# Cross-attention output regrouped to the reference's head-major reshape, and the later layers put back

A Trainium2 kernel in Tile, reviewed for correctness before it was run.

## The reference

~~~python
import numpy as np
import jax
import jax.numpy as jnp
def _softmax(x, axis=-1):
    return jax.nn.softmax(x, axis=axis)
def _gelu(x):
    return jax.nn.gelu(x, approximate=True)
def _silu(x):
    return jax.nn.silu(x)
def _sigmoid(x):
    return jax.nn.sigmoid(x)
def _layernorm(x, axis=-1, eps=1e-05):
    m = jnp.mean(x, axis=axis, keepdims=True)
    v = jnp.var(x, axis=axis, keepdims=True)
    return (x - m) / jnp.sqrt(v + eps)
def _scatter_add(tgt, idx, src, axis=0):
    return tgt.at[idx].add(src)
def _segment_sum(src, seg, n):
    return jax.ops.segment_sum(src, seg, n)
kernel_name = 'mk_perceiver_d1_seqx_r4_095fae'
def setup_inputs(seed: int=0):
    np.random.seed(seed)
    _w = jnp.asarray
    def _rec_inputs():
        import jax
        import jax.numpy as jnp
        _rk = jax.random.key(seed)
        x = -0.0002928 + 1 * jax.random.normal(jax.random.fold_in(_rk, 1), (4, 256, 256), jnp.float32)
        _lenS = 256 - jax.random.randint(jax.random.fold_in(_rk, 7), (4,), 0, max(1, 256 // 4) + 1, jnp.int32)
        _lenS2 = 4096 - jax.random.randint(jax.random.fold_in(_rk, 8), (4,), 0, max(1, 4096 // 4) + 1, jnp.int32)
        _ctx_1024P = jax.random.normal(jax.random.fold_in(_rk, 11), (4, 16, 256), jnp.float32)
        _ctx_1024c = jax.random.dirichlet(jax.random.fold_in(_rk, 511), 0.3 * jnp.ones((16,), jnp.float32), (4, 4096))
        _ctx_1024t = jnp.einsum('bsk,bkd->bsd', _ctx_1024c, _ctx_1024P)
        _ctx_1024t = _ctx_1024t * jax.lax.rsqrt(jnp.mean(jnp.square(_ctx_1024t)) + 1e-12) * 0.953939
        ctx_1024 = -1.39393e-06 + 0.999914 * (_ctx_1024t + 0.3 * jax.random.normal(jax.random.fold_in(_rk, 611), (4, 4096, 256), jnp.float32))
        return (x, ctx_1024)
    x, ctx_1024 = _rec_inputs()
    def _L0_xattn_setup():
        import jax, jax.numpy as jnp
        import numpy as np
        D_MODEL = 256
        N_HEADS = 16
        D_HEAD = D_MODEL // N_HEADS
        key = jax.random.key(seed)
        ks = jax.random.split(key, 11)
        B, T = (2, 512)
        s = 1.0 / np.sqrt(D_MODEL)
        return {'query': jax.random.normal(ks[0], (B, T, D_MODEL), dtype=jnp.float32), 'key': jax.random.normal(ks[1], (B, T, D_MODEL), dtype=jnp.float32), 'value': jax.random.normal(ks[2], (B, T, D_MODEL), dtype=jnp.float32), 'Wq': jax.random.normal(ks[3], (D_MODEL, D_MODEL), dtype=jnp.float32) * s, 'bq': jnp.zeros((D_MODEL,), dtype=jnp.float32), 'Wk': jax.random.normal(ks[4], (D_MODEL, D_MODEL), dtype=jnp.float32) * s, 'bk': jnp.zeros((D_MODEL,), dtype=jnp.float32), 'Wv': jax.random.normal(ks[5], (D_MODEL, D_MODEL), dtype=jnp.float32) * s, 'bv': jnp.zeros((D_MODEL,), dtype=jnp.float32), 'Wh': jax.random.normal(ks[6], (D_MODEL, D_MODEL), dtype=jnp.float32) * s, 'bh': jnp.zeros((D_MODEL,), dtype=jnp.float32)}
    _L0_xattn_all = _L0_xattn_setup()
    _L0_xattn_in = {k: v for k, v in _L0_xattn_all.items() if k in ('Wq', 'bq', 'Wk', 'bk', 'Wv', 'bv', 'Wh', 'bh')}
    del _L0_xattn_all
    def _L0_attn_setup():
        import jax, jax.numpy as jnp
        import numpy as np
        EMBED = 256
        HEADS = 16
        HD = EMBED // HEADS
        M = 32
        R = 2
        EPS = 1e-06
        C_CONST = 2.0 + EPS
        CHUNK = 128
        def _features(x, omega, quad_nodes, quad_weights):
            B, H, T, D = x.shape
            xn = x / jnp.maximum(jnp.linalg.norm(x, axis=-1, keepdims=True), 1e-12)
            proj = jnp.einsum('bhtd,rhdm->rbhtm', xn, omega)
            s = quad_nodes[:, None, None, None, None]
            sqrt_2s = jnp.sqrt(2.0 * jnp.maximum(s, 0.0))
            arg = jnp.clip(proj * sqrt_2s - s, -20.0, 20.0)
            feat = jnp.exp(arg) / np.sqrt(M).astype(np.float32)
            feat = feat * jnp.sqrt(jnp.maximum(quad_weights, 0.0))[:, None, None, None, None]
            return jnp.transpose(feat, (1, 2, 3, 0, 4)).reshape(B, H, T, R * M)
        key = jax.random.key(seed)
        ks = jax.random.split(key, 4)
        B, T = (2, 512)
        x = jax.random.normal(ks[0], (B, T, EMBED), jnp.float32)
        Wqkv = jax.random.normal(ks[1], (EMBED, 3 * EMBED), jnp.float32) * 0.02
        bqkv = jnp.zeros((3 * EMBED,), jnp.float32)
        Wout = jax.random.normal(ks[2], (EMBED, EMBED), jnp.float32) * 0.02
        bout = jnp.zeros((EMBED,), jnp.float32)
        omega = jax.random.normal(ks[3], (R, HEADS, HD, M), jnp.float32)
        nodes, weights = np.polynomial.laguerre.laggauss(R)
        quad_nodes = jnp.asarray(nodes / C_CONST, jnp.float32)
        quad_weights = jnp.asarray(weights * (C_CONST / 4.0), jnp.float32)
        return {'x': x, 'Wqkv': Wqkv, 'bqkv': bqkv, 'Wout': Wout, 'bout': bout, 'omega': omega, 'quad_nodes': quad_nodes, 'quad_weights': quad_weights}
    _L0_attn_all = _L0_attn_setup()
    _L0_attn_in = {k: v for k, v in _L0_attn_all.items() if k in ('Wqkv', 'bqkv', 'Wout', 'bout', 'omega', 'quad_nodes', 'quad_weights')}
    del _L0_attn_all
    def _L0_ffn_setup():
        import jax, jax.numpy as jnp
        import numpy as np
        DIM = 256
        HIDDEN = 768
        SCALE = 1.0 / 127.0
        def _dequant(w_int, dtype):
            return w_int.astype(dtype) * jnp.asarray(SCALE, dtype)
        key = jax.random.key(seed)
        k_x, k_g, k_u, k_d = jax.random.split(key, 4)
        x = jax.random.normal(k_x, (4, 512, DIM), dtype=jnp.float32)
        w_gate = jax.random.randint(k_g, (HIDDEN, DIM), -127, 128, dtype=jnp.int32)
        w_up = jax.random.randint(k_u, (HIDDEN, DIM), -127, 128, dtype=jnp.int32)
        w_down = jax.random.randint(k_d, (DIM, HIDDEN), -127, 128, dtype=jnp.int32)
        return {'x': x, 'w_gate': w_gate, 'w_up': w_up, 'w_down': w_down}
    _L0_ffn_all = _L0_ffn_setup()
    _L0_ffn_in = {k: v for k, v in _L0_ffn_all.items() if k in ('w_gate', 'w_up', 'w_down')}
    del _L0_ffn_all
    return {'x': x, 'ctx_1024': ctx_1024, 'L0_xattn_Wq': _L0_xattn_in['Wq'], 'L0_xattn_bq': _L0_xattn_in['bq'], 'L0_xattn_Wk': _L0_xattn_in['Wk'], 'L0_xattn_bk': _L0_xattn_in['bk'], 'L0_xattn_Wv': _L0_xattn_in['Wv'], 'L0_xattn_bv': _L0_xattn_in['bv'], 'L0_xattn_Wh': _L0_xattn_in['Wh'], 'L0_xattn_bh': _L0_xattn_in['bh'], 'L0_attn_Wqkv': _L0_attn_in['Wqkv'], 'L0_attn_bqkv': _L0_attn_in['bqkv'], 'L0_attn_Wout': _L0_attn_in['Wout'], 'L0_attn_bout': _L0_attn_in['bout'], 'L0_attn_omega': _L0_attn_in['omega'], 'L0_attn_quad_nodes': _L0_attn_in['quad_nodes'], 'L0_attn_quad_weights': _L0_attn_in['quad_weights'], 'L0_ffn_w_gate': _L0_ffn_in['w_gate'], 'L0_ffn_w_up': _L0_ffn_in['w_up'], 'L0_ffn_w_down': _L0_ffn_in['w_down']}
def reference(x, ctx_1024, L0_xattn_Wq, L0_xattn_bq, L0_xattn_Wk, L0_xattn_bk, L0_xattn_Wv, L0_xattn_bv, L0_xattn_Wh, L0_xattn_bh, L0_attn_Wqkv, L0_attn_bqkv, L0_attn_Wout, L0_attn_bout, L0_attn_omega, L0_attn_quad_nodes, L0_attn_quad_weights, L0_ffn_w_gate, L0_ffn_w_up, L0_ffn_w_down):
    import jax
    import jax.numpy as jnp
    def _L0_xattn_ref(query, key, value, Wq, bq, Wk, bk, Wv, bv, Wh, bh):
        import jax, jax.numpy as jnp
        import numpy as np
        D_MODEL = 256
        N_HEADS = 16
        D_HEAD = D_MODEL // N_HEADS
        B, T_src, _ = query.shape
        T_dst = key.shape[1]
        Q = query @ Wq.T + bq
        K = key @ Wk.T + bk
        V = value @ Wv.T + bv
        Q = Q.reshape(B, T_src, N_HEADS, D_HEAD).transpose(0, 2, 1, 3)
        K = K.reshape(B, T_dst, N_HEADS, D_HEAD).transpose(0, 2, 1, 3)
        V = V.reshape(B, T_dst, N_HEADS, D_HEAD).transpose(0, 2, 1, 3)
        dot = jnp.einsum('bhsd,bhtd->bhst', Q, K) / np.sqrt(D_HEAD)
        scores = jax.nn.softmax(dot, axis=-1)
        out = jnp.einsum('bhst,bhtd->bhsd', scores, V)
        out = out.reshape(B, T_src, D_MODEL)
        return out @ Wh.T + bh
    def _L0_attn_ref(x, Wqkv, bqkv, Wout, bout, omega, quad_nodes, quad_weights):
        import jax, jax.numpy as jnp
        import numpy as np
        EMBED = 256
        HEADS = 16
        HD = EMBED // HEADS
        M = 32
        R = 2
        EPS = 1e-06
        C_CONST = 2.0 + EPS
        CHUNK = 128
        def _features(x, omega, quad_nodes, quad_weights):
            B, H, T, D = x.shape
            xn = x / jnp.maximum(jnp.linalg.norm(x, axis=-1, keepdims=True), 1e-12)
            proj = jnp.einsum('bhtd,rhdm->rbhtm', xn, omega)
            s = quad_nodes[:, None, None, None, None]
            sqrt_2s = jnp.sqrt(2.0 * jnp.maximum(s, 0.0))
            arg = jnp.clip(proj * sqrt_2s - s, -20.0, 20.0)
            feat = jnp.exp(arg) / np.sqrt(M).astype(np.float32)
            feat = feat * jnp.sqrt(jnp.maximum(quad_weights, 0.0))[:, None, None, None, None]
            return jnp.transpose(feat, (1, 2, 3, 0, 4)).reshape(B, H, T, R * M)
        B, T, C = x.shape
        qkv = x @ Wqkv + bqkv
        q, k, v = jnp.split(qkv, 3, axis=-1)
        resh = lambda t: t.reshape(B, T, HEADS, HD).transpose(0, 2, 1, 3)
        q, k, v = (resh(q), resh(k), resh(v))
        qf = _features(q, omega, quad_nodes, quad_weights)
        kf = _features(k, omega, quad_nodes, quad_weights)
        Fd = R * M
        nc = T // CHUNK
        to_chunks = lambda t, last: t.reshape(B, HEADS, nc, CHUNK, last).transpose(2, 0, 1, 3, 4)
        qc = to_chunks(qf, Fd)
        kc = to_chunks(kf, Fd)
        vc = to_chunks(v, HD)
        def step(carry, inp):
            kv_state, k_state = carry
            q_ch, k_ch, v_ch = inp
            kv_prod = jnp.einsum('bhtf,bhtd->bhtfd', k_ch, v_ch)
            kv_cur = jnp.cumsum(kv_prod, axis=2) + kv_state[:, :, None]
            k_cur = jnp.cumsum(k_ch, axis=2) + k_state[:, :, None]
            ctx = jnp.einsum('bhtf,bhtfd->bhtd', q_ch, kv_cur)
            den = jnp.maximum(jnp.einsum('bhtf,bhtf->bht', q_ch, k_cur), 1e-06)
            out_ch = ctx / den[..., None]
            return ((kv_cur[:, :, -1], k_cur[:, :, -1]), out_ch)
        init = (jnp.zeros((B, HEADS, Fd, HD), jnp.float32), jnp.zeros((B, HEADS, Fd), jnp.float32))
        _, outs = jax.lax.scan(step, init, (qc, kc, vc))
        out = outs.transpose(1, 2, 0, 3, 4).reshape(B, HEADS, T, HD)
        out = out.transpose(0, 2, 1, 3).reshape(B, T, C)
        return out @ Wout + bout
    def _L0_ffn_ref(x, w_gate, w_up, w_down):
        import jax, jax.numpy as jnp
        import numpy as np
        DIM = 256
        HIDDEN = 768
        SCALE = 1.0 / 127.0
        def _dequant(w_int, dtype):
            return w_int.astype(dtype) * jnp.asarray(SCALE, dtype)
        wg = _dequant(w_gate, x.dtype)
        wu = _dequant(w_up, x.dtype)
        wd = _dequant(w_down, x.dtype)
        gate = jnp.einsum('bsd,hd->bsh', x, wg)
        up = jnp.einsum('bsd,hd->bsh', x, wu)
        h = jax.nn.silu(gate) * up
        return jnp.einsum('bsh,dh->bsd', h, wd)
    x = x + _L0_xattn_ref(_layernorm(x, axis=-1), ctx_1024, ctx_1024, L0_xattn_Wq, L0_xattn_bq, L0_xattn_Wk, L0_xattn_bk, L0_xattn_Wv, L0_xattn_bv, L0_xattn_Wh, L0_xattn_bh)
    x = x + _L0_attn_ref(_layernorm(x, axis=-1), L0_attn_Wqkv, L0_attn_bqkv, L0_attn_Wout, L0_attn_bout, L0_attn_omega, L0_attn_quad_nodes, L0_attn_quad_weights)
    x = x + _L0_ffn_ref(_layernorm(x, axis=-1), L0_ffn_w_gate, L0_ffn_w_up, L0_ffn_w_down)
    return x
~~~

## The kernel before

This version gave wrong values:

~~~text
output 0 (4, 256, 256): relative error 1.000e+00 (under 2e-2 is asked for); farthest at (1, 44, 151): 0.29251986742019653 for 4711.93701171875
~~~

~~~python
from contextlib import ExitStack
import numpy as np
import concourse.bass as bass
import concourse.tile as tile
from concourse import mybir
from concourse._compat import with_exitstack
from concourse.masks import make_identity
F32 = mybir.dt.float32
AF = mybir.ActivationFunctionType
ALU = mybir.AluOpType
AX = mybir.AxisListType
PSUM = bass.MemoryType.PSUM
P = 128
B, T, D = 4, 256, 256
S = 4096
H, HD = 16, 16
KC = D // P
NT = B * T // P
NQ = H // 4
CH = 512
NCH = S // CH
KT = CH // P
VW = H * (HD + 1) + 16
R, M = 2, 32
F = R * M
HID = 768
NH = HID // P
LN_EPS = 1e-5
@with_exitstack
def perceiver_layer(
    ctx: ExitStack, tc: tile.TileContext,
    x, ctxT, wqP, bqP, wkP, bkP, wvP, bvP, whT, bh,
    wqkv, bqkv, wout, bout, omega, nodes, weights, w_gate, w_up, w_down,
    out,
):
    nc = tc.nc
    const = ctx.enter_context(tc.tile_pool(name="const", bufs=1))
    def load(src, shape, name, dtype=F32, queue=None, pool=const):
        t = pool.tile(shape, dtype, tag=name, name=name)
        (queue or nc.scalar).dma_start(out=t, in_=src)
        return t
    xr = const.tile([P, NT, D], F32, tag="xr", name="xr")
    for t in range(NT):
        nc.scalar.dma_start(out=xr[:, t, :], in_=x[t * P : (t + 1) * P, :])
    wq_sb = load(wqP, [P, KC, NQ * P], "wq_sb")
    bq_sb = load(bqP, [P, NQ], "bq_sb")
    wk_sb = load(wkP, [P, KC, NQ * P], "wk_sb")
    bk_sb = load(bkP, [P, NQ], "bk_sb")
    wv_sb = load(wvP, [P, KC, VW], "wv_sb")
    bv_sb = load(bvP.partition_broadcast(P), [P, VW], "bv_sb")
    wh_sb = load(whT, [P, KC, D], "wh_sb")
    bh_sb = load(bh.partition_broadcast(P), [P, D], "bh_sb")
    ident = const.tile([P, P], F32, tag="ident", name="ident")
    make_identity(nc, ident)
    eps = const.tile([P, 1], F32, tag="eps", name="eps")
    nc.gpsimd.memset(eps, LN_EPS)
    def layernorm(z, tiles, pool):
        n = len(tiles)
        mv = pool.tile([P, n, 2], F32, tag="ln_mv", name="ln_mv")
        for i, t in enumerate(tiles):
            st = pool.tile([P, 6], F32, tag="ln_st", name="ln_st")
            nc.vector.bn_stats(st, xr[:, t, :])
            nc.vector.bn_aggr(mv[:, i, :], st)
        rs = pool.tile([P, n], F32, tag="ln_rs", name="ln_rs")
        nc.scalar.activation(rs, mv[:, :, 1], AF.Sqrt, bias=eps)
        nc.vector.reciprocal(rs, rs)
        for i, t in enumerate(tiles):
            nc.vector.tensor_scalar(
                z[:, t, :], xr[:, t, :], mv[:, i, 0:1], rs[:, i : i + 1], ALU.subtract, ALU.mult
            )
    def transposed(dst, src, psum, tag):
        n = src.shape[1] // P
        ps = psum.tile([P, n, P], F32, tag=tag, name="tr")
        for k in range(n):
            nc.tensor.transpose(ps[:, k, :], src[:, k * P : (k + 1) * P], ident)
        nc.scalar.copy(dst, ps)
    cross_attention(tc, xr, ctxT, wq_sb, bq_sb, wk_sb, bk_sb, wv_sb, bv_sb, wh_sb, bh_sb,
                    ident, layernorm, transposed)
    for t in range(NT):
        nc.sync.dma_start(out=out[t * P : (t + 1) * P, :], in_=xr[:, t, :])
    return
    late = ctx.enter_context(tc.tile_pool(name="late", bufs=1))
    wqkv_sb = load(wqkv, [P, KC, 3 * D], "wqkv_sb", queue=nc.sync, pool=late)
    bqkv_sb = load(bqkv.partition_broadcast(P), [P, 3 * D], "bqkv_sb", queue=nc.sync, pool=late)
    om_sb = load(omega, [P, 2, P], "om_sb", queue=nc.sync, pool=late)
    nod = load(nodes, [P, 1], "nod", queue=nc.sync, pool=late)
    wei = load(weights, [P, 1], "wei", queue=nc.sync, pool=late)
    wout_sb = load(wout, [P, KC, D], "wout_sb", queue=nc.sync, pool=late)
    bout_sb = load(bout.partition_broadcast(P), [P, D], "bout_sb", queue=nc.sync, pool=late)
    ints = [
        load(src, shape, name, mybir.dt.int32, nc.sync, late)
        for src, shape, name in (
            (w_gate, [P, KC, HID], "wg_i"), (w_up, [P, KC, HID], "wu_i"), (w_down, [P, NH, D], "wd_i"))
    ]
    work = ctx.enter_context(tc.tile_pool(name="work", bufs=2))
    sq2s = late.tile([P, 1], F32, tag="sq2s", name="sq2s")
    nc.vector.tensor_scalar(sq2s, nod, 0.0, 2.0, ALU.max, ALU.mult)
    nc.scalar.activation(sq2s, sq2s, AF.Sqrt)
    fac = late.tile([P, 1], F32, tag="fac", name="fac")
    nc.vector.tensor_scalar(fac, wei, 0.0, 1.0 / M, ALU.max, ALU.mult)
    mask = late.tile([P, 3, P], F32, tag="mask", name="mask")
    nc.gpsimd.memset(mask, 1.0)
    for i in (0, 2):
        nc.gpsimd.affine_select(
            out=mask[:, i, :], in_=mask[:, i, :], compare_op=ALU.is_ge, fill=0.0, base=0,
            pattern=[[1, P]], channel_multiplier=-1,
        )
    z = late.tile([P, NT, D], F32, tag="z", name="z")
    zT = late.tile([P, KC, B * T], F32, tag="zT", name="zT")
    qkT = late.tile([P, 4, B * T], F32, tag="qkT", name="qkT")
    va = late.tile([P, NT, H, HD + 1], F32, tag="va", name="va")
    nc.gpsimd.memset(va[:, :, :, HD : HD + 1], 1.0)
    qk = late.tile([P, NT, 2 * D], F32, tag="qk", name="qk")
    nrm = late.tile([P, NT, 2 * H], F32, tag="nrm", name="nrm")
    att = late.tile([P, NT, D], F32, tag="att", name="att")
    with tc.tile_pool(name="ps_q", bufs=2, space=PSUM) as ps_q:
        layernorm(z, range(NT), work)
        for t in range(NT):
            ts = slice(t * P, (t + 1) * P)
            transposed(zT[:, :, ts], z[:, t, :], ps_q, "tr")
            pqk = ps_q.tile([P, 2 * D], F32, tag="pqk", name="pqk")
            pv = ps_q.tile([P, D], F32, tag="pv", name="pv")
            for ps, cols in ((pqk, slice(0, 2 * D)), (pv, slice(2 * D, 3 * D))):
                for k in range(KC):
                    nc.tensor.matmul(
                        ps, lhsT=zT[:, k, ts], rhs=wqkv_sb[:, k, cols], start=k == 0, stop=k == KC - 1
                    )
            nc.vector.tensor_tensor(qk[:, t, :], pqk, bqkv_sb[:, : 2 * D], ALU.add)
            nc.vector.tensor_tensor(
                va[:, t, :, :HD], pv.rearrange("p (h d) -> p h d", d=HD),
                bqkv_sb[:, 2 * D :].rearrange("p (h d) -> p h d", d=HD), ALU.add,
            )
            sq = work.tile([P, 2 * D], F32, tag="sq", name="sq")
            nc.gpsimd.tensor_tensor(sq, qk[:, t, :], qk[:, t, :], ALU.mult)
            nc.vector.tensor_reduce(nrm[:, t, :], sq.rearrange("p (h d) -> p h d", d=HD), AX.X, ALU.add)
        nc.scalar.activation(nrm, nrm, AF.Sqrt)
        nc.vector.tensor_scalar(nrm, nrm, 1e-12, None, ALU.max)
        nc.vector.reciprocal(nrm, nrm)
        for t in range(NT):
            qkn = work.tile([P, 2 * D], F32, tag="qkn", name="qkn")
            nc.vector.tensor_tensor(
                qkn.rearrange("p (h d) -> p h d", d=HD),
                qk[:, t, :].rearrange("p (h d) -> p h d", d=HD),
                nrm[:, t, :].unsqueeze(2).to_broadcast([P, 2 * H, HD]), ALU.mult,
            )
            transposed(qkT[:, :, t * P : (t + 1) * P], qkn, ps_q, "tr")
    with tc.tile_pool(name="ps_f", bufs=4, space=PSUM) as ps_f, \
            tc.tile_pool(name="ps_a", bufs=2, space=PSUM) as ps_a, \
            tc.tile_pool(name="ps_o", bufs=2, space=PSUM) as ps_o:
        def features(pair):
            rows = slice(32 * (pair % 4), 32 * (pair % 4) + 32)
            got = []
            for s in range(2):
                f = work.tile([P, B * T], F32, tag=f"f{s}", name=f"f{s}")
                for c in range(B * T // 512):
                    cs = slice(c * 512, (c + 1) * 512)
                    ps = ps_f.tile([P, 512], F32, tag="pf", name="pf")
                    nc.tensor.matmul(
                        ps, lhsT=om_sb[rows, pair // 4, :], rhs=qkT[rows, 2 * s + pair // 4, cs],
                        start=True, stop=True,
                    )
                    nc.vector.tensor_scalar(f[:, cs], ps, sq2s, nod, ALU.mult, ALU.subtract)
                nc.gpsimd.tensor_scalar(f, f, 20.0, -20.0, ALU.min, ALU.max)
                nc.scalar.activation(f, f, AF.Exp)
                if s == 1:
                    nc.vector.tensor_scalar(f, f, fac, None, ALU.mult)
                got.append(f)
            return got
        def attend(pair, qf, kf):
            po = ps_o.tile([P, NT, 2, HD + 1], F32, tag="po", name="po")
            for b in range(B):
                ats = []
                for j in range(2):
                    rows = slice(64 * j, 64 * j + 64)
                    t0 = b * T
                    pa = ps_a.tile([P, 3, P], F32, tag="pa", name="pa")
                    nc.tensor.matmul(
                        pa[:, 0:2, :], lhsT=kf[rows, t0 : t0 + P], rhs=qf[rows, t0 : t0 + T],
                        start=True, stop=True,
                    )
                    nc.tensor.matmul(
                        pa[:, 2, :], lhsT=kf[rows, t0 + P : t0 + T], rhs=qf[rows, t0 + P : t0 + T],
                        start=True, stop=True,
                    )
                    at = work.tile([P, 3, P], F32, tag="at", name="at", bufs=4)
                    nc.vector.tensor_tensor(at, pa, mask, ALU.mult)
                    ats.append(at)
                for j, at in enumerate(ats):
                    h = 2 * pair + j
                    nc.tensor.matmul(
                        po[:, 2 * b, j, :], lhsT=at[:, 0, :], rhs=va[:, 2 * b, h, :], start=True, stop=True
                    )
                    for i in range(2):
                        nc.tensor.matmul(
                            po[:, 2 * b + 1, j, :], lhsT=at[:, 1 + i, :], rhs=va[:, 2 * b + i, h, :],
                            start=i == 0, stop=i == 1,
                        )
            den = work.tile([P, NT, 2], F32, tag="den", name="den")
            nc.vector.tensor_scalar(den, po[:, :, :, HD], 1e-6, None, ALU.max)
            nc.vector.reciprocal(den, den)
            nc.vector.tensor_tensor(
                att[:, :, 2 * pair * HD : 2 * (pair + 1) * HD].rearrange("p t (j d) -> p t j d", d=HD),
                po[:, :, :, :HD], den.unsqueeze(3).to_broadcast([P, NT, 2, HD]), ALU.mult,
            )
        ready = features(0)
        for pair in range(H // 2):
            following = features(pair + 1) if pair + 1 < H // 2 else None
            attend(pair, *ready)
            ready = following
    wg, wu, wd = (
        late.tile(list(w.shape), F32, tag=f"w{i}", name=f"w{i}") for i, w in enumerate(ints)
    )
    for w, w_i in zip((wg, wu, wd), ints):
        nc.vector.tensor_scalar(w, w_i, 1.0 / 127.0, None, ALU.mult)
    with tc.tile_pool(name="ps_t", bufs=1, space=PSUM) as ps_t, \
            tc.tile_pool(name="ps_y", bufs=2, space=PSUM) as ps_y, \
            tc.tile_pool(name="ps_g", bufs=2, space=PSUM) as ps_g:
        for t in range(NT):
            oT = work.tile([P, KC, P], F32, tag="oT", name="oT")
            transposed(oT, att[:, t, :], ps_t, "tr")
            py = ps_y.tile([P, D], F32, tag="py", name="py")
            for k in range(KC):
                nc.tensor.matmul(py, lhsT=oT[:, k, :], rhs=wout_sb[:, k, :], start=k == 0, stop=k == KC - 1)
            y = work.tile([P, D], F32, tag="y", name="y")
            nc.vector.tensor_tensor(y, py, bout_sb, ALU.add)
            nc.gpsimd.tensor_tensor(xr[:, t, :], xr[:, t, :], y, ALU.add)
        for half in range(2):
            tiles = range(half * NT // 2, (half + 1) * NT // 2)
            layernorm(z, tiles, work)
            for t in tiles:
                transposed(zT[:, :, t * P : (t + 1) * P], z[:, t, :], ps_t, "tr")
        for half in range(2):
            tok = slice(half * 512, (half + 1) * 512)
            hT = work.tile([P, NH, 512], F32, tag="hT", name="hT")
            for n in range(NH):
                ns = slice(n * P, (n + 1) * P)
                pg = ps_g.tile([P, 512], F32, tag="pg", name="pg")
                pu = ps_g.tile([P, 512], F32, tag="pu", name="pu")
                for ps, w in ((pg, wg), (pu, wu)):
                    for k in range(KC):
                        nc.tensor.matmul(ps, lhsT=w[:, k, ns], rhs=zT[:, k, tok], start=k == 0, stop=k == KC - 1)
                sg = work.tile([P, 512], F32, tag="sg", name="sg")
                nc.scalar.activation(sg, pg, AF.Silu)
                nc.vector.tensor_tensor(hT[:, n, :], sg, pu, ALU.mult)
            for i in range(4):
                t = half * 4 + i
                pd = ps_y.tile([P, D], F32, tag="py", name="pd")
                for n in range(NH):
                    nc.tensor.matmul(
                        pd, lhsT=hT[:, n, i * P : (i + 1) * P], rhs=wd[:, n, :], start=n == 0, stop=n == NH - 1
                    )
                o = work.tile([P, D], F32, tag="o", name="o")
                nc.vector.tensor_tensor(o, pd, xr[:, t, :], ALU.add)
                nc.sync.dma_start(out=out[t * P : (t + 1) * P, :], in_=o)
def cross_attention(tc, xr, ctxT, wq_sb, bq_sb, wk_sb, bk_sb, wv_sb, bv_sb, wh_sb, bh_sb,
                    ident, layernorm, transposed):
    nc = tc.nc
    with ExitStack() as st:
        big = st.enter_context(tc.tile_pool(name="big", bufs=1))
        cpool = st.enter_context(tc.tile_pool(name="cpool", bufs=10))
        kpool = st.enter_context(tc.tile_pool(name="kpool", bufs=2))
        vpool = st.enter_context(tc.tile_pool(name="vpool", bufs=9))
        epool = st.enter_context(tc.tile_pool(name="epool", bufs=2))
        small = st.enter_context(tc.tile_pool(name="small", bufs=2))
        chunks = {}
        def load_ctx(b, which):
            for c in which:
                t = cpool.tile([P, KC, CH], F32, tag="ctx", name="ctx")
                nc.sync.dma_start(out=t, in_=ctxT[b, c])
                chunks[b, c] = t
        load_ctx(0, range(NCH))
        qT = big.tile([P, NQ, B * T], F32, tag="qT", name="qT")
        with tc.tile_pool(name="ln1", bufs=1) as ln1, tc.tile_pool(name="ps_i", bufs=2, space=PSUM) as ps_i:
            z = ln1.tile([P, NT, D], F32, tag="z1", name="z1")
            zT = ln1.tile([P, KC, B * T], F32, tag="zT1", name="zT1")
            layernorm(z, range(NT), small)
            for t in range(NT):
                transposed(zT[:, :, t * P : (t + 1) * P], z[:, t, :], ps_i, "tr")
            for c in range(B * T // 512):
                cs = slice(c * 512, (c + 1) * 512)
                for q in range(NQ):
                    ps = ps_i.tile([P, 512], F32, tag="pq", name="pq")
                    for k in range(KC):
                        nc.tensor.matmul(
                            ps, lhsT=wq_sb[:, k, q * P : (q + 1) * P], rhs=zT[:, k, cs],
                            start=k == 0, stop=k == KC - 1,
                        )
                    nc.vector.tensor_scalar(qT[:, q, cs], ps, bq_sb[:, q : q + 1], None, ALU.add)
        ps_s = st.enter_context(tc.tile_pool(name="ps_s", bufs=2, space=PSUM))
        ps_m = st.enter_context(tc.tile_pool(name="ps_m", bufs=2, space=PSUM))
        ps_v = st.enter_context(tc.tile_pool(name="ps_v", bufs=1, space=PSUM))
        ps_x = st.enter_context(tc.tile_pool(name="ps_x", bufs=1, space=PSUM))
        values = {}
        units = {}
        def prepare(u):
            b, q = divmod(u, NQ)
            kt = kpool.tile([P, S], F32, tag="kt", name="kt")
            mx = small.tile([P, 2, 4, NCH], F32, tag="mx", name="mx")
            neg = small.tile([P, 2, 4, 32], F32, tag="neg", name="neg")
            qa = small.tile([P, T], F32, tag="qa", name="qa")
            units[u] = kt, qa
            nc.gpsimd.memset(neg, 0.0)
            def value(c, i):
                if i == 0:
                    values[b, c] = vpool.tile([P, KT, VW], F32, tag="v", name="v")
                pv = ps_x.tile([P, VW], F32, tag="x", name="pv")
                for k in range(KC):
                    nc.tensor.matmul(
                        pv, lhsT=chunks[b, c][:, k, i * P : (i + 1) * P], rhs=wv_sb[:, k, :],
                        start=k == 0, stop=k == KC - 1,
                    )
                nc.vector.tensor_tensor(values[b, c][:, i, :], pv, bv_sb, ALU.add)
            def key(c):
                pk = ps_x.tile([P, CH], F32, tag="x", name="pk")
                for k in range(KC):
                    nc.tensor.matmul(
                        pk, lhsT=wk_sb[:, k, q * P : (q + 1) * P], rhs=chunks[b, c][:, k, :],
                        start=k == 0, stop=k == KC - 1,
                    )
                nc.scalar.activation(
                    kt[:, c * CH : (c + 1) * CH], pk, AF.Identity, bias=bk_sb[:, q : q + 1]
                )
            def maxima(c, i, j):
                rows = slice(32 * j, 32 * j + 32)
                pm = ps_m.tile([P, CH], F32, tag="pm", name="pm")
                t0 = b * T + i * P
                nc.tensor.matmul(
                    pm, lhsT=qT[rows, q, t0 : t0 + P], rhs=kt[rows, c * CH : (c + 1) * CH],
                    start=True, stop=True,
                )
                nc.vector.tensor_reduce(mx[:, i, j, c : c + 1], pm, AX.X, ALU.max)
            def shift():
                nc.vector.tensor_reduce(neg[:, :, :, 0], mx, AX.X, ALU.max, negate=True)
                pn = ps_x.tile([P, T], F32, tag="x", name="pn")
                for i in range(2):
                    nc.tensor.transpose(
                        pn[:, i * P : (i + 1) * P], neg[:, i].rearrange("p j r -> p (j r)"), ident
                    )
                nc.vector.tensor_tensor(qa, pn, qT[:, q, b * T : (b + 1) * T], ALU.add)
            work = []
            for c in range(NCH):
                work.append(lambda c=c: key(c))
                if q == 0:
                    work += [lambda c=c, i=i: value(c, i) for i in range(KT)]
                if c > 0:
                    work += [lambda c=c, i=i, j=j: maxima(c - 1, i, j) for i in range(2) for j in range(4)]
            work += [lambda i=i, j=j: maxima(NCH - 1, i, j) for i in range(2) for j in range(4)]
            return work + [shift]
        outs = {}
        def finish(u, av):
            b, q = divmod(u, NQ)
            if q == 0:
                outs[b] = small.tile([P, 2, D], F32, tag="on", name="on")
            on = outs[b]
            def normalise():
                pt = ps_x.tile([P, 2, 4, 32], F32, tag="x", name="pt")
                for i in range(2):
                    nc.tensor.transpose(
                        pt[:, i].rearrange("p j r -> p (j r)"), av[:, i * P : (i + 1) * P], ident
                    )
                rd = small.tile([P, 2, 4], F32, tag="rd", name="rd")
                nc.vector.reciprocal(rd, pt[:, :, :, HD])
                nc.vector.tensor_tensor(
                    on[:, :, q * 64 : (q + 1) * 64].rearrange("p i (j d) -> p i j d", d=HD),
                    pt[:, :, :, :HD], rd.unsqueeze(3).to_broadcast([P, 2, 4, HD]), ALU.mult,
                )
            def project(i):
                t = 2 * b + i
                oT = small.tile([P, KC, P], F32, tag="oT1", name="oT1")
                transposed(oT, on[:, i, :], ps_x, "x")
                py = ps_x.tile([P, D], F32, tag="x", name="py1")
                for k in range(KC):
                    nc.tensor.matmul(py, lhsT=oT[:, k, :], rhs=wh_sb[:, k, :], start=k == 0, stop=k == KC - 1)
                y = small.tile([P, D], F32, tag="y1", name="y1")
                nc.vector.tensor_tensor(y, py, bh_sb, ALU.add)
                nc.gpsimd.tensor_tensor(xr[:, t, :], xr[:, t, :], y, ALU.add)
            return [normalise] + ([lambda i=i: project(i) for i in range(2)] if q == NQ - 1 else [])
        for piece in prepare(0):
            piece()
        after = []
        for u in range(B * NQ):
            b, q = divmod(u, NQ)
            if b + 1 < B and q >= 2:
                load_ctx(b + 1, range(0, 2) if q == 2 else range(2, NCH))
            kt, qa = units.pop(u)
            fill = after + (prepare(u + 1) if u + 1 < B * NQ else [])
            n_steps = S // (2 * P)
            slots, done, step = 4 * (n_steps - 2), 0, 0
            def fill_in():
                nonlocal done, step
                step += 1
                while done < len(fill) and done * slots < step * len(fill):
                    fill[done]()
                    done += 1
            pav = ps_v.tile([P, T], F32, tag="pav", name="pav")
            def scores(n):
                es = []
                for g in range(2):
                    ps = ps_s.tile([P, 2, 2, T], F32, tag="ps", name="ps")
                    for i in range(2):
                        for j in range(2):
                            rows = slice(32 * (2 * g + j), 32 * (2 * g + j) + 32)
                            ks = slice((2 * n + i) * P, (2 * n + i + 1) * P)
                            nc.tensor.matmul(
                                ps[:, j, i, :], lhsT=kt[rows, ks], rhs=qa[rows, :], start=True, stop=True
                            )
                    e = epool.tile([P, 2, 2, T], F32, tag=f"e{g}", name=f"e{g}")
                    nc.scalar.activation(e, ps, AF.Exp, scale=0.25)
                    es.append(e)
                    fill_in()
                return es
            def product(n, es):
                for i in range(2):
                    t = 2 * n + i
                    v = values[b, t // KT]
                    for h in range(4):
                        c0 = (4 * q + h) * (HD + 1)
                        nc.tensor.matmul(
                            pav[32 * h : 32 * h + 32, :], lhsT=v[:, t % KT, c0 : c0 + 32],
                            rhs=es[h // 2][:, h % 2, i, :], start=t == 0, stop=t == S // P - 1,
                        )
                    fill_in()
            es = scores(0)
            for n in range(n_steps):
                following = scores(n + 1) if n + 1 < n_steps else None
                product(n, es)
                es = following
            av = small.tile([P, T], F32, tag="av", name="av")
            nc.vector.tensor_copy(av, pav)
            after = finish(u, av)
        for piece in after:
            piece()
def _heads_apart(w, ones):
    out = np.zeros((H, 32) + w.shape[1:], w.dtype)
    out[:, 1 : 1 + HD] = w.reshape((H, HD) + w.shape[1:])
    if ones:
        out[:, 0] = 1
    return out.reshape((H * 32,) + w.shape[1:])
def _rows(w):
    return w.reshape(-1, P, w.shape[-1]).transpose(1, 0, 2)
def _laid_out(x, ctx_1024, p):
    f32 = np.float32
    wv = np.zeros((VW, D), f32)
    bv = np.zeros((VW,), f32)
    wv[: H * (HD + 1)].reshape(H, HD + 1, D)[:, :HD] = p["xattn_Wv"].reshape(H, HD, D)
    bv[: H * (HD + 1)].reshape(H, HD + 1)[:, :HD] = p["xattn_bv"].reshape(H, HD)
    bv[: H * (HD + 1)].reshape(H, HD + 1)[:, HD] = 1
    om = np.zeros((2, 4, 2, HD, 2, R, M), f32)
    by_head = p["attn_omega"].transpose(1, 2, 0, 3).reshape(2, 4, 2, HD, R, M)
    for j in range(2):
        om[:, :, j, :, j] = by_head[:, :, j]
    per_feature = lambda v: np.tile(np.repeat(v, M), 2).reshape(P, 1)
    return {
        "x": x.reshape(B * T, D),
        "ctxT": ctx_1024.reshape(B, NCH, CH, KC, P).transpose(0, 1, 4, 3, 2),
        "wqP": _rows(_heads_apart(p["xattn_Wq"], False).T),
        "bqP": _heads_apart(p["xattn_bq"], False).reshape(NQ, P).T,
        "wkP": _rows(_heads_apart(p["xattn_Wk"], False).T),
        "bkP": _heads_apart(p["xattn_bk"], True).reshape(NQ, P).T,
        "wvP": _rows(wv.T),
        "bvP": bv,
        "whT": _rows(p["xattn_Wh"].T),
        "bh": p["xattn_bh"],
        "wqkv": _rows(p["attn_Wqkv"]),
        "bqkv": p["attn_bqkv"],
        "wout": _rows(p["attn_Wout"]),
        "bout": p["attn_bout"],
        "omega": om.reshape(2, P, P).transpose(1, 0, 2),
        "nodes": per_feature(p["attn_quad_nodes"]),
        "weights": per_feature(p["attn_quad_weights"]),
        "w_gate": _rows(p["ffn_w_gate"].T),
        "w_up": _rows(p["ffn_w_up"].T),
        "w_down": _rows(p["ffn_w_down"].T),
    }
def kernel(**inputs):
    import concourse.bacc as _bacc
    from concourse.bass_utils import run_bass_kernel_spmd as _run
    params = {k[3:]: np.asarray(v) for k, v in inputs.items() if k.startswith("L0_")}
    laid_out = _laid_out(np.asarray(inputs["x"]), np.asarray(inputs["ctx_1024"]), params)
    nc = _bacc.Bacc("TRN2", target_bir_lowering=False, num_devices=1)
    arrays, args = {}, []
    for name, a in laid_out.items():
        a = np.ascontiguousarray(a)
        arrays[f"in_{name}_dram"] = a
        args.append(
            nc.dram_tensor(f"in_{name}_dram", a.shape, mybir.dt.from_np(a.dtype), kind="ExternalInput").ap()
        )
    out = nc.dram_tensor("out_0_dram", (B * T, D), F32, kind="ExternalOutput").ap()
    with tile.TileContext(nc) as tc:
        perceiver_layer(tc, *args, out)
    r = _run(nc, [arrays], core_ids=[0])
    return r.results[0]["out_0_dram"].reshape(B, T, D)
~~~

## The change

The reference reshapes cross-attention from (B, H, T, HD) straight to (B, T, D), so each head fills sixteen whole output rows, and each row holds sixteen consecutive tokens side by side. The change rebuilds that layout on chip. Each normalised head is spread over sixteen column groups by a token-modulo-16 mask, then a matmul against a token-div-16 selector yields the transposed operand of the output projection directly. Two head groups complete one 128-row tile, which is projected and added to the residual. The early store and return are removed, so linear attention and the gated FFN run again.

~~~diff
--- before.py
+++ after.py
@@ -75,11 +75,8 @@
             nc.tensor.transpose(ps[:, k, :], src[:, k * P : (k + 1) * P], ident)
         nc.scalar.copy(dst, ps)
     cross_attention(tc, xr, ctxT, wq_sb, bq_sb, wk_sb, bk_sb, wv_sb, bv_sb, wh_sb, bh_sb,
                     ident, layernorm, transposed)
-    for t in range(NT):
-        nc.sync.dma_start(out=out[t * P : (t + 1) * P, :], in_=xr[:, t, :])
-    return
     late = ctx.enter_context(tc.tile_pool(name="late", bufs=1))
     wqkv_sb = load(wqkv, [P, KC, 3 * D], "wqkv_sb", queue=nc.sync, pool=late)
     bqkv_sb = load(bqkv.partition_broadcast(P), [P, 3 * D], "bqkv_sb", queue=nc.sync, pool=late)
     om_sb = load(omega, [P, 2, P], "om_sb", queue=nc.sync, pool=late)
@@ -345,14 +342,20 @@
                 if c > 0:
                     work += [lambda c=c, i=i, j=j: maxima(c - 1, i, j) for i in range(2) for j in range(4)]
             work += [lambda i=i, j=j: maxima(NCH - 1, i, j) for i in range(2) for j in range(4)]
             return work + [shift]
-        outs = {}
+        at_rest = big.tile([P, 16], F32, tag="at_rest", name="at_rest")
+        nc.vector.tensor_reduce(at_rest, ident.rearrange("p (a r) -> p r a", r=16), AX.X, ALU.add)
+        at_row = big.tile([P, 8], F32, tag="at_row", name="at_row")
+        nc.vector.tensor_reduce(at_row, ident.rearrange("p (a r) -> p a r", r=16), AX.X, ALU.add)
+        rows_of = {}
         def finish(u, av):
             b, q = divmod(u, NQ)
-            if q == 0:
-                outs[b] = small.tile([P, 2, D], F32, tag="on", name="on")
-            on = outs[b]
+            if q % 2 == 0:
+                rows_of[b] = small.tile([P, KC, 2, 4, 2, 8], F32, tag="oT1", name="oT1")
+            oT = rows_of[b]
+            on = small.tile([P, 2, 4, HD], F32, tag="on", name="on")
+            apart = [small.tile([P, 4, 16, HD], F32, tag="apart", name="apart") for _ in range(2)]
             def normalise():
                 pt = ps_x.tile([P, 2, 4, 32], F32, tag="x", name="pt")
                 for i in range(2):
                     nc.tensor.transpose(
@@ -360,22 +363,39 @@
                     )
                 rd = small.tile([P, 2, 4], F32, tag="rd", name="rd")
                 nc.vector.reciprocal(rd, pt[:, :, :, HD])
                 nc.vector.tensor_tensor(
-                    on[:, :, q * 64 : (q + 1) * 64].rearrange("p i (j d) -> p i j d", d=HD),
-                    pt[:, :, :, :HD], rd.unsqueeze(3).to_broadcast([P, 2, 4, HD]), ALU.mult,
+                    on, pt[:, :, :, :HD], rd.unsqueeze(3).to_broadcast([P, 2, 4, HD]), ALU.mult
                 )
-            def project(i):
-                t = 2 * b + i
-                oT = small.tile([P, KC, P], F32, tag="oT1", name="oT1")
-                transposed(oT, on[:, i, :], ps_x, "x")
+                for i in range(2):
+                    for j in range(4):
+                        nc.gpsimd.tensor_tensor(
+                            apart[i][:, j], on[:, i, j, :].unsqueeze(1).to_broadcast([P, 16, HD]),
+                            at_rest.unsqueeze(2).to_broadcast([P, 16, HD]), ALU.mult,
+                        )
+            def regroup():
+                pr = ps_x.tile([P, KC, 4, 2, 8], F32, tag="x", name="pr")
+                for i in range(2):
+                    for j in range(4):
+                        for k in range(KC):
+                            nc.tensor.matmul(
+                                pr[:, k, j, i, :],
+                                lhsT=apart[i][:, j, 8 * k : 8 * k + 8, :].rearrange("p r d -> p (r d)"),
+                                rhs=at_row, start=True, stop=True,
+                            )
+                nc.vector.tensor_copy(oT[:, :, q % 2], pr)
+            def project():
+                t = 2 * b + q // 2
                 py = ps_x.tile([P, D], F32, tag="x", name="py1")
                 for k in range(KC):
-                    nc.tensor.matmul(py, lhsT=oT[:, k, :], rhs=wh_sb[:, k, :], start=k == 0, stop=k == KC - 1)
+                    nc.tensor.matmul(
+                        py, lhsT=oT[:, k].rearrange("p g j i a -> p (g j i a)"), rhs=wh_sb[:, k, :],
+                        start=k == 0, stop=k == KC - 1,
+                    )
                 y = small.tile([P, D], F32, tag="y1", name="y1")
                 nc.vector.tensor_tensor(y, py, bh_sb, ALU.add)
                 nc.gpsimd.tensor_tensor(xr[:, t, :], xr[:, t, :], y, ALU.add)
-            return [normalise] + ([lambda i=i: project(i) for i in range(2)] if q == NQ - 1 else [])
+            return [normalise, regroup] + ([project] if q % 2 == 1 else [])
         for piece in prepare(0):
             piece()
         after = []
         for u in range(B * NQ):
~~~

## The check

The check is the build for the chip, then a run in the instruction-level simulator with its race detector on. The run must end, and the outputs must be finite and agree with the reference within bounds. The ways it can end:

A. it passes
B. a data race: two accesses to the same memory (SBUF, PSUM or DRAM) that nothing orders, a PSUM bank conflict among them
C. a semaphore race: a wait that different increments can meet, or an increment or clear that is not ordered with a wait and can change what the wait sees
D. deadlock or hang: instructions wait on each other for ever, whether the build finds the cycle, the simulator stops, or the run times out
E. NaN or inf turns up in an output or on the way
F. wrong values: finite, but they differ from the reference by more than the check allows
G. a read of memory that was never written or still holds another tile's data, or an access out of bounds
H. the build refuses the kernel: no space, an operand or instruction that the hardware rules do not allow, or a check of the builder such as low-precision accumulation
I. the chip stops the program with an error

## The review, before the run

**Index map.** In the reference, head h, token s, channel d lands at row 16h + s//16, column (s%16)·16 + d.
- `at_rest[p, r]` sums `ident[p, 16a+r]` over a, so it is 1 where p%16 = r. `at_row[p, a]` is 1 where p//16 = a.
- The matmul therefore gives `pr[(r,d), k, j, i, a] = on[16a+r, i, j, d]`, with r from 8k to 8k+7. Partition (r%8)·16+d of chunk k is column k·128+partition, which matches `_rows(Wh.T)`.
- The flattened row is 64g + 16j + 8i + a. With head 4q+j and s//16 = 8i+a, that is the right row of tile `t = 2 * b + q // 2`.
- Every sum has one nonzero term, so regrouping adds no meaningful error.

**Tile lifetimes.**
- `oT1`: written in two halves (q even, q odd) and read by `project` at odd q. The next tile's first write is in a later unit. Two slots suffice.
- `apart`: two tiles per unit in two slots. `regroup` of one unit precedes `normalise` of the next, so no slot waits on a later reader.
- `ps_x` has one slot. `pt`, `pr` and `py` each live within one piece, and the pieces run in sequence.
- Closures bind `q`, `oT`, `on` and `apart` per call of `finish`.

**Filling.** `slots` is 56 and `fill_in` runs 64 times, so the whole list is emitted by step 56. In a q=3 unit the list grows from 106 to 107 pieces. `value(b+1, 1)` is emitted at step 5 instead of 4 and waits for the slot of `values[b, 0]`. The products that free it need neither `ps_x` nor that slot. The earlier version ran with the same wait, one step tighter.

**PSUM.** `pr` uses 512 bytes of one bank. Its 16 matmuls are single-shot (`start=True, stop=True`) on disjoint columns, so clearing written-bits spoils no partial sum. In `po`, the two-step accumulation has no other start between its halves, because same-bank writes stay in order. Each phase uses at most 8 banks.

**SBUF per partition.** Cross-attention with `ln1` open takes about 208,260 bytes. The restored part, with `const`, `late` and `work`, takes about 208,350. The Trainium skill's SBUF page leaves about 208 KiB (212,992). Both fit, with under 5 KB spare.

**Restored part.**
- `om` is block diagonal per head pair, and feature order (j, r, m) matches `sq2s`, `nod` and `fac`. Scaling only k by w/M equals scaling both factors by its square root.
- Mask blocks 0 and 2 keep query ≥ key, and block 1 is all ones, which is causal over 256 tokens.
- The ones column of `va` gives the denominator, and the attention output is head-interleaved as this reference branch requires.
- FFN weights are laid out K-major, integers are scaled by 1/127, and the residual is added before the store.
- Input dictionary order matches the parameter list.

**Uninitialised reads.** All 128 rows of `pav` are written by the four 32-row products. `neg` is memset, and both halves of `oT` are written before `project`. No new division appears.

**Ordering.** The GpSimd products, PE matmuls and Vector copy all touch tracked tiles, and `late` reuses memory only after the earlier pools close. The in-place `xr` updates follow the first layernorm.

**Least trusted place.** `nc.vector.tensor_copy(oT[:, :, q % 2], pr)` carries four free dimensions, more than any other operand here. They are [2, 4, 2, 8] on both sides, and the inner three are contiguous, so they should fit a 4-D pattern or merge. Next come operand checks in the restored part, such as the 3-D output `pa[:, 0:2, :]` against a flat rhs, which the early return hid from the last build.

Chances: A 79%, B 2%, C 1%, D 3%, E 1%, F 6%, G 1%, H 6%, I 1%.

Forecast: A

## The result

The version passed the check.

## Why

The pass supports three things together: the new row map, the slot counts, and the restored layers. It does not test each of them alone, and a fault in a layer that adds little to the output could hide under the 2e-2 bound.

**Row map.** The reference reshapes (B, H, T, HD) to (B, T, D) without a transpose, so head h, token s, channel d goes to row 16h + s//16, column 16(s%16) + d.
- `at_rest` keeps token p only in column group r = p%16. `at_row` sends it to a = p//16.
- The matmul writes `pr[:, k, j, i, :]`. The copy puts it in half `q % 2`, and `"p g j i a -> p (g j i a)"` reads row 64g + 16j + 8i + a.
- Head 4q+j has first row 64q + 16j. Two units fill 128 rows, so `t = 2 * b + q // 2` is the tile.
- Declaring the tiles in order i, j while keeping this flattening would give 64g + 32i + 8j + a. That would be finite, wrong and silent (not run).

**`oT` halves.** `rows_of[b]` is made at even q. `[normalise, regroup] + ([project] if q % 2 == 1 else [])` puts both copies before the projection in code order, and the tracked tile orders the engines. A projection at even q would have read an unwritten half (not run).

**`apart`.** Two tiles fill two slots. `regroup` reads both before the next unit's `normalise` writes, so the wait always has a reader ahead of it.

**PSUM.** All sixteen matmuls into `pr` use `start=True, stop=True` on disjoint columns of one bank. No partial sum is open there, so clearing written-bits costs nothing. Splitting one of these sums over two matmuls, with other starts in between, would have been unsafe.

**The nine value slots.** The waiter comes first in code order. In a q = 3 unit with a batch item after it, the first `value` piece of chunk 1 is index 8 of 107 and is emitted at fill step 5, since 8·56 = 448 < 5·107. The holder comes later: the last readers of `values[b, 0]` are the products of trip n = 1, emitted just before steps 9 and 10. So the value write waits for products that follow it. Those products need neither `ps_x` nor the slot, and the scheduler may place ready work ahead of the blocked pieces. The version before had the same wait, with index 7 of 106 at step 4, and it ran to the end.

**Space.** The two phases need about 208,000 bytes per partition each, under the review's limit of about 208 KiB. The build accepted this.

**The run before.** Its error of 1.000 does not test the layout. That version stored `xr` and returned before linear attention and the FFN, and 0.29 against 4711.9 fits the missing layers. The old row order, with `t = 2 * b + i`, also disagrees with the reference by reading, but no run shown separates the two faults.

The evidence does not give the size of the remaining error under 2e-2, nor how little SBUF is really spare. No run isolates the regrouping from the restored layers.

## On a chip

The Trainium skill's page "ScalarE: Activation LUTs" says that the chip evaluates these functions by piecewise cubics that are not fp32-exact, with `exp` measured up to 165 ULP off and `sqrt` given a loose budget. How far that moves this output, which uses `Exp`, `Sqrt` and `Silu`, is open. Speed and behaviour on a device are shown by no run here.

## The review in hindsight

The deciding step was the index map: "The flattened row is 64g + 16j + 8i + a." It was carried through to the tile number and to the column order of `wh_sb`, which settles a part of the change that could be silently wrong. Checking the restored layers line by line mattered as much, because the early return meant the run before could not vouch for them.

One argument was thinner than it looked. "The products that free it need neither `ps_x` nor that slot" leaves out that those products share TensorE with the blocked `ps_x` pieces and come after them in code order. The missing step is that ready matmuls may be scheduled ahead. The review's appeal to the earlier version, which ended with the same wait, is good evidence for that step, though the new schedule itself had not yet been built.

The place named as least trusted, the copy into `oT[:, :, q % 2]`, was reasonable to doubt and was accepted by the build.

## What to carry to other kernels

When a layout is rebuilt by selector matmuls, write out source and destination indices symbolically and follow them through every rearrange to the weight that consumes them, because a swapped axis can give finite wrong values. When an early return is removed, treat everything behind it as unbuilt and untested, and review it in full. When a filler schedule gains a piece, recount at which step each slot is asked for and which later work frees it, and ask whether that work can run ahead of the waiter.
